# A change to a kernel

A Trainium2 kernel in raw Bass. Each change is traced through the code before it is run; then its result is given, and at the end why.

## The inputs

From the reference program:

~~~python
kernel_name = 'mk_decoder_preln_d1_seqx_r4_61b5e3'
~~~

The reference program's inputs, by name, type and shape:

~~~text
x: float32 [16, 256, 256]
ctx_1024: float32 [16, 256, 256]
L0_attn_Wk: float32 [256, 256]
L0_attn_bk: float32 [256]
L0_attn_Wv: float32 [256, 256]
L0_attn_bv: float32 [256]
L0_attn_Wq: float32 [256, 256]
L0_attn_bq: float32 [256]
L0_xattn_Wq: float32 [256, 1024]
L0_xattn_bq: float32 [1024]
L0_xattn_Wk: float32 [256, 1024]
L0_xattn_bk: float32 [1024]
L0_xattn_Wv: float32 [256, 1024]
L0_xattn_bv: float32 [1024]
L0_xattn_Wo: float32 [1024, 256]
L0_xattn_bo: float32 [256]
L0_ffn_W_up: float32 [64, 1024]
L0_ffn_A_up: float32 [64, 64, 32]
L0_ffn_B_up: float32 [64, 64, 32]
L0_ffn_scale_up: float32 [1]
L0_ffn_bias_up: float32 [4096]
L0_ffn_W_down: float32 [64, 4096]
L0_ffn_A_down: float32 [64, 32, 64]
L0_ffn_B_down: float32 [64, 32, 64]
L0_ffn_scale_down: float32 [1]
L0_ffn_bias_down: float32 [1024]
~~~

## The kernel

This version passes the check below. Parts that the changes do not touch are left out, as marked.

~~~python
import math
from contextlib import ExitStack
import numpy as np
import concourse.bass as bass
from concourse import mybir
F32 = mybir.dt.float32
I32 = mybir.dt.int32
U32 = mybir.dt.uint32
ALU = mybir.AluOpType
ACT = mybir.ActivationFunctionType
P = 128
BATCH, SEQ, DIM = 16, 256, 256
RT = SEQ // P
CT = DIM // P
HEADS, KEY = 16, 64
PAIRS = HEADS // 2
EXPERTS, TOPK = 64, 2
TOKENS = SEQ * DIM // 1024
D1, F1 = 32, 64
UP_TOK = P // D1
UP_GROUPS = TOKENS // UP_TOK
UP_PAIRS = UP_GROUPS // 2
DN_TOK = 8
DN_GROUPS = TOKENS // DN_TOK
DN_PAIRS = DN_GROUPS // 2
UP_SLOTS, DN_SLOTS = 4, 4
CHOOSERS = {"sync": {"up": range(0, 4), "dn": range(0)},
            "pool": {"up": range(4, 6), "dn": range(8, 16)},
            "dve": {"up": range(0), "dn": range(0, 4)},
            "act": {"up": range(6, 8), "dn": range(4, 8)}}
LAST_CHOOSERS = {"sync": {"up": range(0, 2), "dn": range(0, 0)},
                 "pool": {"up": range(2, 4), "dn": range(11, 16)},
                 "dve": {"up": range(4, 5), "dn": range(0, 5)},
                 "act": {"up": range(5, 8), "dn": range(5, 11)}}
HELD = 32
ROUTER_CUTS = 4
LN_EPS = 1e-5
BIG = 1.0e12
TOP = 3.0e38
SLOPES = [2.0 ** (-0.5 * (h + 1)) for h in range(HEADS)]
def at(b, per_batch, k):
    return b * per_batch + k
def after(eng, sem, value):
    if value > 0:
        eng.wait_ge(sem, value)
def spread(ap, axis, n):
    wide = ap.unsqueeze(axis)
    shape = list(wide.shape)
    shape[axis] = n
    return wide.to_broadcast(shape)
ORDER = """
weigh.1@3 exp.5@2 choose_pool.6@3 choose_pool.7@3 pv.3@2 pre.0@3 turn_a.4@2 catch_a.4@2 v_keep.3@2 f.2@1 keep_out.3@2
score.6@2 up.2@3 cumulate@1 choose_act.8@3 choose_act.9@3 x2_bias@3 load_ctx@1 turn_b.4@2 k.0@1 choose_sync.8@3
scale.5@2 catch_b.4@2 weigh.2@3 pre.1@3 mask.6@2 f_keep.2@1 product_q@1 choose_pool.8@3 choose_pool.9@3 pv.4@2
choose_sync.9@3 cross.1@1 lane.1@1 up.3@3 choose_sync.10@3 choose_act.10@3 exp.6@2 choose_sync.11@3 x1_bias@2 pre.2@3
turn_a.5@2 catch_a.5@2 k.1@1 turn_b.5@2 keep_out.4@2 weigh.3@3 choose_act.11@3 choose_act.12@3 scale.6@2 catch_b.5@2
up.4@3 pre.3@3 choose_pool.10@3 choose_act.13@3 score.7@2 choose_sync.12@3 choose_sync.13@3 choose_sync.14@3
choose_pool.11@3 choose_pool.12@3 choose_pool.13@3 weigh.4@3 pv.5@2 Q@1 k_keep.0@1 turn_a.6@2 keep_out.5@2 catch_a.6@2
# ... lines 59 to 65 stand in the diff
top_up@2 choose_pool.16@3 choose_pool.17@3 choose_pool.18@3 choose_pool.19@3 q.2@1 q.3@1 choose_dve.17@3 exp.0@1
scale.0@1 gap_up@2 q_keep.2@1 turn1 choose_dve.18@3 weights_up@2 turn_a.0@1 choose_act.17@3 score.1@1 q_keep.3@1
catch_a.0@1 dn_first.0@3 turn_b.0@1 mask.1@1 choose_act.18@3 choose_act.19@3 spread_up@2 v.0@1 dn_weigh.0@3 keep_up@2
choose_sync.0@2 xnT1 dn_second.0@3 exp.1@1 catch_b.0@1 choose_dve.19@3 score.2@1 dn_first.1@3 v_keep.0@1 scale.1@1
pv.0@1 y_keep.0@3 mask.2@1 dn_weigh.1@3 choose_sync.1@2 choose_sync.2@2 choose_act.0@2 choose_sync.3@2
choose_pool.20@3 choose_act.20@3 choose_act.21@3 choose_act.1@2 turn_a.1@1 choose_dve.20@3 f.0 dn_second.1@3
choose_act.2@2 score.3@1 exp.2@1 choose_act.3@2 choose_dve.21@3 choose_pool.21@3 dn_first.2@3 y_keep.1@3
choose_dve.22@3 scale.2@1 dn_weigh.2@3 catch_a.1@1 f_keep.0 keep_out.0@1 choose_pool.22@3 choose_act.4@2
choose_act.22@3 choose_dve.23@3 f.1 turn_b.1@1 catch_b.1@1 mask.3@1 choose_sync.4@2 choose_sync.5@2 choose_sync.6@2
choose_sync.7@2 f_keep.1 v.1@1 turn_a.2@1 pv.1@1 choose_pool.23@3 dn_second.2@3 choose_act.23@3 choose_pool.0@2
own_dve@2 exp.3@1 dn_first.3@3 score.4@1 y_keep.2@3 catch_a.2@1 turn_b.2@1 catch_b.2@1 dn_weigh.3@3 keep_out.1@1
v_keep.1@1 v.2@1 scale.3@1 dn_second.3@3 pv.2@1 choose_pool.1@2 turn_a.3@1 y_keep.3@3 mask.4@1 choose_pool.2@2
y_turn@3 choose_pool.3@2 own_act@2 choose_pool.4@2 final@3 store@3 choose_pool.5@2 v_keep.2@1 catch_a.3@1 exp.4@1
v.3@1 turn_b.3@1 cross.0 product_kv keep_out.2@1 lane.0 up.0@2 catch_b.3@1 weigh.0@2 score.5@1 up.1@2 choose_act.5@2
choose_act.6@2 choose_act.7@2 scale.4@1 mask.5@1
"""
DRAIN = """
pre.0@14 pv.3@15 turn_a.4@15 catch_a.4@15 keep_out.3@15 weigh.1@14 turn_b.4@15 catch_b.4@15 score.6@15 mask.6@15
exp.5@15 choose_act.8@14 up.2@14 exp.6@15 choose_pool.6@14 choose_pool.7@14 scale.5@15 pv.4@15 choose_pool.8@14
pre.1@14 turn_a.5@15 catch_a.5@15 weigh.2@14 v_keep.3@15 up.3@14 scale.6@15 weigh.3@14 turn_b.5@15 choose_act.9@14
catch_b.5@15 score.7@15 pre.2@14 choose_sync.8@14 choose_sync.9@14 choose_sync.10@14 choose_sync.11@14
choose_sync.12@14 x1_bias@15 mask.7@15 turn_a.6@15 choose_act.10@14 choose_pool.9@14 keep_out.4@15 choose_pool.10@14
exp.7@15 warm.0@15 choose_act.11@14 pv.5@15 choose_sync.13@14 up.4@14 scale.7@15 catch_a.6@15 keep_out.5@15
choose_act.12@14 choose_act.13@14 pre.3@14 turn_b.6@15 catch_b.6@15 choose_act.14@14 pv.6@15 keep_out.6@15
# ... lines 90 to 96 stand in the diff
choose_act.18@14 choose_act.19@14 spread_up@15 keep_up@15 dn_first.0@14 dn_weigh.0@14 dn_second.0@14 choose_dve.19@14
own_act@15 choose_act.0@15 choose_act.20@14 choose_dve.20@14 choose_act.1@15 choose_act.21@14 y_keep.0@14
choose_dve.21@14 choose_sync.0@15 choose_sync.1@15 choose_sync.2@15 choose_act.2@15 choose_pool.19@14 dn_first.1@14
dn_weigh.1@14 dn_second.1@14 y_keep.1@14 choose_dve.0@15 choose_dve.1@15 choose_dve.2@15 choose_dve.3@15
choose_pool.20@14 choose_pool.21@14 choose_sync.3@15 choose_act.22@14 choose_dve.22@14 choose_act.23@14
choose_act.3@15 choose_pool.22@14 dn_first.2@14 dn_weigh.2@14 warm.2@15 choose_dve.23@14 choose_pool.23@14
dn_second.2@14 y_keep.2@14 dn_first.3@14 choose_pool.0@15 warm.3@15 dn_weigh.3@14 choose_pool.1@15 dn_second.3@14
y_keep.3@14 choose_pool.2@15 choose_dve.4@15 choose_dve.5@15 choose_pool.3@15 warm.4@15 warm.5@15 warm.6@15 y_turn@14
final@14 choose_dve.6@15 choose_dve.7@15 up.0@15 weigh.0@15 up.1@15 pre.0@15 choose_pool.4@15 choose_pool.5@15
choose_pool.6@15 choose_pool.7@15 choose_sync.4@15 choose_sync.5@15 choose_sync.6@15 choose_sync.7@15 warm.7@15
weigh.1@15 choose_dve.8@15 choose_pool.8@15 choose_pool.9@15 store@14 warm.8@15 choose_sync.8@15 warm.9@15
choose_act.4@15 choose_act.5@15 up.2@15 warm.10@15 choose_act.6@15 choose_sync.9@15 choose_act.7@15 choose_act.8@15
choose_act.9@15 choose_act.10@15 choose_sync.10@15 weigh.2@15 pre.1@15 up.3@15 choose_act.11@15 choose_act.12@15
choose_act.13@15 choose_pool.10@15 weigh.3@15 pre.2@15 choose_pool.11@15 warm.11@15 warm.12@15 warm.13@15
choose_dve.9@15 up.4@15 choose_dve.10@15 choose_dve.11@15 warm.14@15 weigh.4@15 pre.3@15 choose_dve.12@15
choose_dve.13@15 choose_pool.12@15 choose_pool.13@15 choose_dve.14@15 choose_dve.15@15 choose_pool.14@15
choose_pool.15@15 choose_sync.11@15 warm.15@15 warm.16@15 up.5@15 pre.4@15 weigh.5@15 choose_act.14@15
# ... lines 114 to 120 stand in the diff
choose_dve.20@15 y_keep.0@15 choose_pool.18@15 choose_act.20@15 choose_pool.19@15 dn_first.1@15 dn_weigh.1@15
choose_act.21@15 choose_dve.21@15 choose_pool.20@15 choose_pool.21@15 dn_second.1@15 dn_first.2@15 choose_dve.22@15
y_keep.1@15 dn_weigh.2@15 choose_dve.23@15 choose_pool.22@15 choose_pool.23@15 warm.39@15 choose_act.22@15
choose_act.23@15 dn_second.2@15 y_keep.2@15 dn_first.3@15 dn_weigh.3@15 dn_second.3@15 y_keep.3@15 y_turn@15 final@15
store@15
"""
P_USERS = ("turn1", "f", "inverse", "turn2", "k", "v", "q")
F_USERS = ("ln3_turn", "up", "dn_first", "y_turn")
G_USERS = ("logits_up", "spread_up", "up", "router_dn", "spread_dn", "dn_second", "y_turn")
def chooser(name, layer, b):
    return (CHOOSERS if b < BATCH - 1 else LAST_CHOOSERS)[name][layer]
def made(name, layer, b, n):
    size = (UP_GROUPS, DN_GROUPS)[layer]
    return (b * size if chooser(name, ("up", "dn")[layer], 0) else 0) + n
def steps_in_order():
    order = []
    for word in ORDER.split():
        step, _, lag = word.partition("@")
        name, _, n = step.partition(".")
        order.append((name, int(n) if n else None, int(lag or 0)))
    for turn in range(BATCH + 1):
        for name, n, lag in order:
            if 0 <= turn - lag < BATCH:
                yield name, n, turn - lag
    for word in DRAIN.split():
        step, _, b = word.partition("@")
        name, _, n = step.partition(".")
        yield name, int(n) if n else None, int(b)
def run(steps):
    for name, n, b in steps_in_order():
        if name in steps:
            if n is None:
                steps[name](b)
            else:
                steps[name](b, n)
# ... lines 156 to 161 left out
def decoder_layer(nc, t, out):
    ctx = ExitStack()
    with ctx:
        def sb(name, shape, dt=F32):
            return ctx.enter_context(nc.sbuf_tensor(name, shape, dt))
        def sem(name):
            return ctx.enter_context(nc.semaphore(name))
# ... lines 169 to 175 left out
        wo = sb("wo", [P, PAIRS, DIM])
# ... lines 177 to 195 left out
        x1 = sb("x1", [P, RT, DIM])
        x1b = sb("x1b", [P, RT, DIM])
        x2 = sb("x2", [P, RT, DIM])
# ... lines 199 to 203 left out
        xn3T = sb("xn3T", [P, 4 * CT, TOKENS])
# ... lines 205 to 208 left out
        root, inv_root = sb("root", [P, RT]), sb("inv_root", [P, RT])
# ... lines 210 to 225 left out
        hT = sb("hT", [P, F1 // 2, TOKENS])
# ... lines 227 to 238 left out
        pm = [sb("pm_up", [P, UP_GROUPS * TOPK]), sb("pm_dn", [P, TOKENS])]
        offsets = [sb(f"offsets{i}", [1, TOKENS * TOPK], I32) for i in (0, 1)]
        SPREAD = 2 * TOKENS * TOPK
# ... lines 242 to 245 left out
        bnat = fourier[:, 4, 0:6].rearrange("p (j i) -> p j i", j=2)
        bv_wide = h[:, 0:PAIRS * P].rearrange("p (m n) -> p m n", m=PAIRS)
        bo_row = spare[0:1, 2048:2048 + DIM]
        def bank(name):
            return ctx.enter_context(nc.psum_tensor(name, [P, 512], F32))
        S0, S1, PT, X, P0, P1, F, G = (bank(n) for n in ("S0", "S1", "PT", "X", "P0", "P1", "F", "G"))
        S = [S0, S1]
        p_turns, f_turns, g_turns = turns_of(P_USERS, None), turns_of(F_USERS, ("up", UP_PAIRS)), turns_of(G_USERS, ("up", 0))
        fourier_tables, key_tables, attn_tables, ffn_tables = (
            sem("fourier_tables"), sem("key_tables"), sem("attn_tables"), sem("ffn_tables"))
        folded, folded_kept, bv_spread, bias_made, bq_made, vals_ones, exponents = (
            sem("folded"), sem("folded_kept"), sem("bv_spread"), sem("bias_made"), sem("bq_made"), sem("vals_ones"),
            sem("exponents"))
        x_loaded, ctx_loaded, out_stored = sem("x_loaded"), sem("ctx_loaded"), sem("out_stored")
        ln_stats = [sem(f"ln{i}_stats") for i in (1, 2, 3)]
        ln_moments = [sem(f"ln{i}_moments") for i in (1, 2, 3)]
        ln_rstd = [sem(f"ln{i}_rstd") for i in (1, 2, 3)]
        ln_done = [sem(f"ln{i}_done") for i in (1, 2, 3)]
        xn_turned, f_done, k_done, v_done, q_done = (
            sem("xn_turned"), sem("f_done"), sem("k_done"), sem("v_done"), sem("q_done"))
        p_kept, f_kept, g_kept = [sem("p0_kept"), sem("p1_kept")], sem("f_kept"), sem("g_kept")
        straight, crossed, lane_fixed = sem("straight"), sem("crossed"), sem("lane_fixed")
        summed, Q_ready = sem("summed"), sem("Q_ready")
        inverse_done, fpower_kept = sem("inverse_done"), sem("fpower_kept")
        fnorm_step, fscale_ready = sem("fnorm_step"), sem("fscale_ready")
        x1_done, x1_biased, x2_done = sem("x1_done"), sem("x1_biased"), sem("x2_done")
        scores_done, scores_masked, probs_ready = sem("scores_done"), sem("scores_masked"), sem("probs_ready")
        probs_turned, probsT_act, probsT_dve = sem("probs_turned"), sem("probsT_act"), sem("probsT_dve")
        rinv_ready, probs_scaled = sem("rinv_ready"), sem("probs_scaled")
        pv_done, pair_kept, wo_done = sem("pv_done"), sem("pair_kept"), sem("wo_done")
        xn3_turned, own_act, own_dve = sem("xn3_turned"), sem("own_act"), sem("own_dve")
        chosen = {name: [sem(f"chosen_{name}_up"), sem(f"chosen_{name}_dn")] for name in CHOOSERS}
# ... lines 278 to 283 stand in the diff
        gap_ready, route_step, route_ready = of_layers("gap_ready"), of_layers("route_step"), of_layers("route_ready")
        route_spread, pm_ready, offsets_ready = of_layers("route_spread"), of_layers("pm_ready"), of_layers("offsets_ready")
        first_done, second_done = of_layers("first_done"), of_layers("second_done")
        h_ready, y_turned = sem("h_ready"), sem("y_turned")
        FOURIER_LOADS = 6
        KEY_LOADS = 7
        ATTN_LOADS = 3
        FFN_LOADS = 10
        block = ctx.enter_context(nc.Block())
        def p_bank(name, n, b):
            turn, which = divmod(p_turns[name, n, b], 2)
            return (P0, P1)[which], p_kept[which], turn
        def wait_p(eng, name, n, b):
            _, kept, turn = p_bank(name, n, b)
            eng.wait_ge(kept, turn + 1)
        def wait_f(eng, name, n, b):
# ... lines 300 to 305 stand in the diff
            src = xn3T[il * D1:(il + 1) * D1, :, :].rearrange("j a (v h p) -> j h v p a", h=2, p=UP_TOK)
            return dst[:, k, il], src[:, 1 - half]
        def share_of(name, layer, b):
            units = chooser(name, layer, b)
            return units, units.start * (UP_GROUPS if layer == "up" else DN_GROUPS)
        def choosers_of(layer, b):
            return [name for name in CHOOSERS if chooser(name, layer, b)]
        def loaded(units):
            return 4 if 4 * len(units) <= HELD else 2
        def fetch_offsets(held, kind, c, n, name):
            layer, g, step = ("up", n, 2 * F1) if n < UP_GROUPS else ("dn", n - UP_GROUPS, 2 * D1)
            units, first = share_of(name, layer, c)
            ahead = loaded(units)
            if g % ahead:
                return
            first += g * len(units)
            values = nc.values_load_multi_w_load_instructions(
                offsets[layer == "dn"][0:1, first:first + ahead * len(units)], engines=[kind], min_val=0, max_val=(EXPERTS - 1) * step,
                skip_runtime_bounds_check_because="an index of one of 64 logits times the table's step")[1]
            for i, value in enumerate(values):
                later, unit = divmod(i, len(units))
                held[later, units[unit]] = value
        def choose_up(copy, held, g, units):
            v, half = divmod(g, 2)
            to = chosen_up[v % UP_SLOTS]
            for unit in units:
                n, k = divmod(unit, TOPK)
                row = (1 - half) * F1 + k * D1
                last = copy(to[row:row + D1, n * 2 * F1:(n + 1) * 2 * F1],
                            experts_up[k][:, bass.ds(held[g % loaded(units), unit], 2 * F1)])
            return last
        def choose_dn(copy, held, i, units):
            to = chosen_dn[i % DN_SLOTS]
            for unit in units:
                n, k = divmod(unit, TOPK)
                half, u = divmod(n, DN_TOK // 2)
                a, b = ((u * TOPK + k) * 2 + half) * D1, A_DN + (u * TOPK + k) * D1
                dst = to[half * F1:(half + 1) * F1, a:a + D1]
                dst = bass.AP(dst.tensor, dst.offset, [dst.ap[0], [b - a, 2], [1, D1]])
                src = experts_dn[:, bass.ds(held[i % loaded(units), unit], 2 * D1)]
                last = copy(dst, src.rearrange("p (m c) -> p m c", m=2))
            return last
        def choosing(eng, copy, kind, name):
            held = {}
            def choose(c, n):
# ... lines 351 to 353 left out
                if layer == 0:
                    after(eng, second_done[0], at(c, UP_PAIRS, n // 2 - UP_SLOTS + 1))
                    choose_up(copy, held[layer], n, chooser(name, "up", c)).then_inc(chosen[name][0], 1)
                else:
                    i = n - UP_GROUPS
                    after(eng, second_done[1], at(c, DN_PAIRS, (i - DN_SLOTS) // 2 + 1))
                    choose_dn(copy, held[layer], i, chooser(name, "dn", c)).then_inc(chosen[name][1], 1)
            held[0], held[1] = {}, {}
            return choose
        @block.sync
        def _(sp):
            for dst, src in ((wnat[:, 0], t["Wk"]), (wnat[:, 1], t["Wv"]), (wnat[:, 2], t["Wq"]), (dft, t["dft"])):
                sp.dma_start(dst, src.rearrange("(j p) c -> p j c", p=P)).then_inc(fourier_tables, 16)
            sp.dma_start(bnat, t["b_fourier"]).then_inc(fourier_tables, 16)
            sp.dma_start(ident[:, :], t["ident"]).then_inc(fourier_tables, 16)
            def load_x(f):
# ... lines 370 to 382 left out
            def choose(c, g):
                v, half = divmod(g, 2)
# ... lines 385 to 387 left out
                after(sp, second_done[0], at(c, UP_PAIRS, v - UP_SLOTS + 1))
                for unit in units:
                    n, k = divmod(unit, TOPK)
                    row = (1 - half) * F1 + k * D1
# ... lines 392 to 396 left out
            for dst, name in ((wk, "xWk"), (wo, "xWo")):
                sp.dma_start(dst[:, :, :], t[name].rearrange("(j p) c -> p j c", p=P)).then_inc(key_tables, 16)
            for dst, name in ((bq, "xbq"), (bk, "xbk"), (bv, "xbv"), (q_scale, "q_scale")):
                sp.dma_start(dst[:, :], t[name]).then_inc(key_tables, 16)
            sp.dma_start(bo_row, t["xbo"]).then_inc(key_tables, 16)
            sp.dma_start(idft[:, :, :], t["idft"].rearrange("(j p) c -> p j c", p=P)).then_inc(attn_tables, 16)
            for dst, name in ((wv, "xWv"), (wq, "xWq")):
                sp.dma_start(dst[:, :, :], t[name].rearrange("(j p) c -> p j c", p=P)).then_inc(attn_tables, 16)
            sp.dma_start(distance[:, :], t["distance"]).then_inc(ffn_tables, 16)
            for dst, name in ((r_up, "r_up"), (r_dn, "r_dn")):
                sp.dma_start(dst[:, :, :], t[name]).then_inc(ffn_tables, 16)
            for dst, name in ((experts_up[0], "experts_up"), (experts_up[1], "experts_up"), (experts_dn, "experts_dn"),
                              (bias_up[:, :], "bias_up"), (bias_dn[:, :], "bias_dn")):
                sp.dma_start(dst, t[name]).then_inc(ffn_tables, 16)
            sp.dma_start(scale_up[:, :], t["scale_up"].to_broadcast([P, 1])).then_inc(ffn_tables, 16)
            sp.dma_start(scale_dn[:, :], t["scale_dn"].to_broadcast([P, 1])).then_inc(ffn_tables, 16)
            run({"load_x": load_x, "load_ctx": load_ctx, "store": store, "choose_sync": choose})
            sp.wait_ge(out_stored, 16 * BATCH)
        @block.gpsimd
        def _(pool):
# ... lines 417 to 421 left out
            pool.memset(root[:, :], 0.5).then_inc(exponents, 1)
# ... lines 423 to 433 left out
            def fpower_root(f):
                pool.wait_ge(fpower_kept, at(f, 2, 2))
                pool.tensor_tensor(fnorm[:, :], fpower[:, :], root[:, :], ALU.pow).then_inc(fnorm_step, 1)
# ... lines 437 to 446 left out
                    wait_p(pool, "f", 2, f)
                    left, right = KV, qF
                pool.tensor_tensor(prodB[:, 0:256], left[:, 0:256], right[:, 256:512], ALU.mult).then_inc(crossed, 1)
                pool.tensor_tensor(prodB[:, 256:512], left[:, 256:512], right[:, 0:256], ALU.mult).then_inc(crossed, 1)
                pool.wait_ge(crossed, at(f, 4, 2 * k + 2))
            def lane(f, k):
                pool.wait_ge(straight, at(f, 2, k + 1))
                pool.wait_ge(crossed, at(f, 4, 2 * k + 2))
                to, zero = (0, 256) if k == 0 else (256, 0)
                pool.tensor_copy(prodB[0:1, to:to + 256], prodA[0:1, 256:512]).then_inc(lane_fixed, 1)
                pool.memset(prodB[0:1, zero:zero + 256], 0.0).then_inc(lane_fixed, 1)
                pool.wait_ge(lane_fixed, at(f, 6, 3 * k + 2))
                pool.memset(prodA[0:1, 256:512], 0.0).then_inc(lane_fixed, 1)
                pool.wait_ge(lane_fixed, at(f, 6, 3 * k + 3))
            def bias_x1(b):
                wait_p(pool, "inverse", None, b)
                pool.wait_ge(x1_done, b + 1)
                pool.wait_ge(bias_made, 1)
                after(pool, x2_done, at(b, 2, 0))
                pool.tensor_tensor(x1b[:, :, :], x1[:, :, :], spread(out_bias[:, :], 1, RT), ALU.add).then_inc(x1_biased, 1)
                pool.wait_ge(x1_biased, b + 1)
            def bias_x2(c):
                pool.wait_ge(ffn_tables, 16 * FFN_LOADS)
                pool.wait_ge(x2_done, at(c, 2, 2))
                after(pool, out_stored, at(c, 16, 0))
                pool.tensor_tensor(x2b[:, :, :], x2[:, :, :], spread(bias_dn[:, :], 1, RT), ALU.add).then_inc(x2_biased, 1)
                pool.wait_ge(x2_biased, c + 1)
            choose_units = choosing(pool, pool.tensor_copy, mybir.EngineType.Pool, "pool")
            def choose(c, n):
                choose_units(c, n)
                if n < UP_GROUPS:
# ... lines 478 to 484 stand in the diff
        @block.scalar
        def _(act):
            act.wait_ge(folded, 3)
            for i, s in enumerate((S0, S1, PT)):
                act.copy(wf[:, :, i, :], s[:, :].rearrange("p (j f) -> p j f", j=CT)).then_inc(folded_kept, 1)
            act.wait_ge(folded, 4)
            act.copy(bf[:, :, 0:3], P0[:, 0:8].rearrange("p (j i) -> p j i", j=2)[:, :, 0:3]).then_inc(folded_kept, 1)
            act.wait_ge(folded_kept, 4)
            def xnT_keep(f, k):
                bank, kept, _ = p_bank(("turn1", "turn2")[k - 1], None, f)
                act.wait_ge(xn_turned, at(f, 2, k))
                if k == 1:
                    after(act, q_done, at(f, 4, 0))
                else:
                    act.wait_ge(f_done, at(f, 3, 3))
                act.copy(xnT[:, :, :], bank[:, :].rearrange("p (c s) -> p c s", c=CT)).then_inc(kept, 1)
            def f_keep(f, i):
                dst = (kF, vF, qF)[i]
                bank, kept, _ = p_bank("f", i, f)
                act.wait_ge(f_done, at(f, 3, i + 1))
                act.activation(dst[:, 0:256], bank[:, 0:256], ACT.Identity, bias=bf[:, 0, i:i + 1])
                act.activation(dst[:, 256:512], bank[:, 256:512], ACT.Identity, bias=bf[:, 1, i:i + 1]).then_inc(kept, 1)
            def k_keep(f, r):
                bank, kept, _ = p_bank("k", r, f)
                act.wait_ge(k_done, at(f, 4, r + 1))
                after(act, scores_done, at(f, 16, 4 * r + 4 - 16))
                for i in range(2):
                    m = 2 * r + i
                    last = act.activation(kT[:, m, :], bank[:, i * 256:(i + 1) * 256], ACT.Identity, bias=bk[:, m:m + 1])
                last.then_inc(kept, 1)
            def v_keep(f, j):
                bank, kept, _ = p_bank("v", j, f)
                act.wait_ge(v_done, at(f, 4, j + 1))
                after(act, pv_done, at(f, 8, 2 * j + 2 - 8))
                act.copy(vals[:, :, 4 * j:4 * j + 4, :],
                         bank[:, :].rearrange("p (t h d) -> p t h d", t=RT, d=KEY)).then_inc(kept, 1)
            def q_keep(f, r):
                bank, kept, _ = p_bank("q", r, f)
                act.wait_ge(q_done, at(f, 4, r + 1))
                after(act, scores_done, at(f, 16, 4 * r + 4 - 16))
# ... lines 525 to 531 left out
            def power(f):
                bank, _, _ = p_bank("inverse", None, f)
                if f == 0:
                    act.wait_ge(folded, 5)
                    act.copy(out_bias[:, :], X[:, 0:DIM]).then_inc(bias_made, 1)
                act.wait_ge(inverse_done, at(f, 1, 1))
                for rt in range(RT):
                    cols = slice(rt * DIM, (rt + 1) * DIM)
                    act.activation(squares[:, cols], bank[:, cols], ACT.Square,
                                   accum_out=fpower[:, rt:rt + 1]).then_inc(fpower_kept, 1)
            def exp(b, s):
                for e in (2 * s, 2 * s + 1):
                    act.wait_ge(scores_masked, at(b, 32, 2 * e + 2))
                    for rt, (lo, hi) in enumerate(((0, 128), (128, 384))):
                        act.activation(probs[:, e % 4, lo:hi], probs[:, e % 4, lo:hi], ACT.Exp,
                                       bias=neg_max[:, e % 4, rt:rt + 1], scale=-1.0,
                                       accum_out=rsum[:, e % 4, rt:rt + 1]).then_inc(probs_ready, 1)
            def catch_a(b, s):
                act.wait_ge(probs_turned, at(b, 16, 2 * s + 1))
                after(act, pv_done, at(b, 8, s))
                act.copy(probsT[0][:, :], PT[:, 0:384]).then_inc(probsT_act, 1)
            def keep_out(b, m):
                act.wait_ge(pv_done, at(b, 8, m + 1))
                after(act, wo_done, at(b, 2, 0))
                act.copy(attnT[:, m, :], X[:, 0:256]).then_inc(pair_kept, 1)
            def ln3_keep(c):
                act.wait_ge(xn3_turned, at(c, 1, 1))
                after(act, own_dve, at(c, 8, 0))
                act.copy(xn3T[:, :, :].rearrange("p (r c) n -> p c n r", c=CT),
                         F[:, :].rearrange("p (c n r) -> p c n r", c=CT, r=4)).then_inc(f_kept, 1)
            def spread_tokens(c):
                wait_f(act, "ln3_turn", None, c)
                act.wait_ge(zeroed, 1 + DN_SLOTS)
                after(act, first_done[0], at(c, UP_PAIRS, 0))
                for n in (0, 1):
                    for il in range(4):
                        act.copy(*own_parts(n, il)).then_inc(own_act, 1)
            def gap_of(c, layer):
                act.wait_ge(gap_ready[layer], c + 1)
# ... lines 571 to 591 stand in the diff
            pe.wait_ge(fourier_tables, 16 * FOURIER_LOADS)
            for i, s in enumerate((S0, S1, PT)):
                for ct in range(CT):
                    for j in range(2):
                        mm = pe.matmul(s[:, ct * 256:(ct + 1) * 256], wnat[:, i, j, ct * P:(ct + 1) * P],
                                       dft[:, j, :], start=(j == 0), stop=(j == 1))
                mm.then_inc(folded, 1)
            for half in range(2):
                for j in range(2):
                    mm = pe.matmul(P0[:, 4 * half:4 * half + 3], dft[:, j, half * P:(half + 1) * P],
                                   bnat[:, j, :], start=(j == 0), stop=(j == 1))
            mm.then_inc(folded, 1)
            pe.wait_ge(folded_kept, 4)
            def make_bias():
                pe.wait_ge(bv_spread, 1)
                pe.wait_ge(vals_ones, 3)
                for m in range(PAIRS):
                    pe.matmul(X[:, 0:DIM], bv_wide[:, m, :], wo[:, m, :], start=(m == 0), stop=False)
                pe.matmul(X[:, 0:DIM], route_ones[F1:F1 + 1, :], bo_row, start=False, stop=True).then_inc(folded, 1)
            def take_p(name, n, f):
                bank, kept, turn = p_bank(name, n, f)
                after(pe, kept, turn)
                return bank
            def turn_xn(f, k):
                bank = take_p(("turn1", "turn2")[k], None, f)
                pe.wait_ge(ln_done[k], at(f, 2, 2))
                for ct in range(CT):
                    for rt in range(RT):
                        mm = pe.transpose(bank[:, ct * 256 + rt * P:ct * 256 + (rt + 1) * P],
                                          xn[:, rt, ct * P:(ct + 1) * P], ident[:, :])
                mm.then_inc(xn_turned, 1)
            def f_proj(f, i):
                bank = take_p("f", i, f)
                wait_p(pe, "turn1", None, f)
                for half in range(2):
                    for ct in range(CT):
                        mm = pe.matmul(bank[:, half * 256:(half + 1) * 256], wf[:, ct, i, half * P:(half + 1) * P],
# ... lines 629 to 652 left out
            def inverse(f):
# ... lines 654 to 658 left out
                for rt in range(RT):
                    for half in range(2):
                        mm = pe.matmul(bank[:, rt * 256:(rt + 1) * 256], Q[:, half * 256 + rt * P:half * 256 + (rt + 1) * P],
                                       idft[:, half, :], start=(half == 0), stop=(half == 1))
                mm.then_inc(inverse_done, 1)
            def q_proj(f, r):
                bank = take_p("q", r, f)
                pe.wait_ge(attn_tables, 16 * ATTN_LOADS)
                wait_p(pe, "turn2", None, f)
# ... lines 668 to 673 left out
            def score(b, m):
# ... lines 675 to 678 left out
                after(pe, scores_masked, at(b, 32, 4 * m))
# ... lines 680 to 692 left out
            def turn_a(b, m):
                if m > 0:
                    pe.wait_ge(probsT_dve, at(b, 8, m))
                else:
                    after(pe, x2_done, at(b, 2, 0))
# ... lines 698 to 716 left out
                mm.then_inc(pv_done, 1)
            def wo_proj(b, rt):
                to = (X, PT)[rt]
                if rt == 0:
                    pe.wait_ge(pair_kept, at(b, 8, 8))
                    pe.wait_ge(probsT_dve, at(b, 8, 8))
                for m in range(PAIRS):
                    mm = pe.matmul(to[:, 0:256], attnT[:, m, rt * P:(rt + 1) * P], wo[:, m, :],
                                   start=(m == 0), stop=(m == PAIRS - 1))
                mm.then_inc(wo_done, 1)
            def take_f(name, n, c):
                after(pe, f_kept, f_turns[name, n, c])
            def take_g(name, n, c):
                after(pe, g_kept, g_turns[name, n, c])
            def ln3_turn(c):
                take_f("ln3_turn", None, c)
                pe.wait_ge(ln_done[2], at(c, 2, 2))
                for ct in range(CT):
                    for rt in range(RT):
                        mm = pe.transpose(F[:, ct * 256 + rt * P:ct * 256 + (rt + 1) * P],
                                          xn3[:, rt, ct * P:(ct + 1) * P], ident[:, :])
                mm.then_inc(xn3_turned, 1)
            def logits_up(c):
                take_g("logits_up", None, c)
                wait_f(pe, "ln3_turn", None, c)
                pe.wait_ge(ffn_tables, 16 * FFN_LOADS)
                for r in range(UP_TOK):
                    for ct in range(CT):
                        n = r * CT + ct
                        mm = pe.matmul(G[0:F1, 0:EXPERTS], xn3T[:, r * CT + ct, :], r_up[:, n, :],
                                       start=(n == 0), stop=(n == 2 * UP_TOK - 1))
# ... lines 748 to 754 stand in the diff
                    to = o % 2 * F1
                    mm = pe.matmul(G[to:to + F1, 0:EXPERTS], hT[:, o, :], r_dn[:, o, :],
                                   start=(o < 2), stop=(o >= F1 // 2 - 2))
                if part == ROUTER_CUTS - 1:
                    mm.then_inc(parts_done, 1)
            def fold_logits(c):
                pe.wait_ge(parts_kept, at(c, 1, 1))
                if c == 0:
                    pe.wait_ge(fold_made, 1)
                pe.matmul(G[0:F1, EXPERTS:2 * EXPERTS], fold[:, :], parts[:, :], start=True, stop=True)\
                  .then_inc(logits_done[1], 1)
            def route_spreading(c, layer):
                take_g(("spread_up", "spread_dn")[layer], None, c)
                pe.wait_ge(route_ready[layer], at(c, 2, 2))
                pe.matmul(G[:, 128:384], route_ones[:, :], route_diag[layer][:, :], start=True, stop=True).then_inc(route_spread[layer], 1)
            def up(c, v):
                if v < UP_PAIRS:
                    take_f("up", v, c)
                    if v == 0:
                        pe.wait_ge(own_act, at(c, 8, 8))
                        pe.wait_ge(own_dve, at(c, 8, 8))
                    for name in choosers_of("up", c):
                        if name != "sync":
                            pe.wait_ge(chosen[name][0], made(name, 0, c, 2 * v + 2))
                    slot, before = v % UP_SLOTS, c * UP_PAIRS // UP_SLOTS
                    pe.wait_ge(brought[slot], 2 * 16 * (before * len(chooser("sync", "up", 0))
                                                        + (v // UP_SLOTS + 1) * len(chooser("sync", "up", c))))
                w = v - 1
                if w >= 0:
                    take_g("up", v, c)
                    wait_f(pe, "up", w, c)
                for p in range(UP_TOK):
                    m, a, b, one = v * UP_TOK + p, 2 * p * F1, (2 * p + 1) * F1, slice(p * F1, (p + 1) * F1)
                    halves = [slice(half * F1, (half + 1) * F1) for half in range(2)]
# ... lines 789 to 800 left out
            def dn_first(c, i):
                take_f("dn_first", i, c)
                if i == 0:
                    pe.wait_ge(h_ready, at(c, 2, 2))
# ... lines 805 to 807 left out
                for j in (0, 1):
                    g, slot = i + j * DN_PAIRS, (2 * i + j) % DN_SLOTS
                    for u in range(DN_TOK // 2):
                        for half in range(2):
                            rows = slice(half * F1, (half + 1) * F1)
# ... lines 813 to 844 left out
            run({"warm": keep_busy, "turn1": lambda f: turn_xn(f, 0), "turn2": lambda f: turn_xn(f, 1), "f": f_proj, "k": k_proj, "v": v_proj,
                 "inverse": inverse, "q": q_proj, "score": score, "turn_a": turn_a, "turn_b": turn_b, "pv": pv,
                 "wo": wo_proj, "ln3_turn": ln3_turn, "logits_up": logits_up, "spread_up": lambda c: route_spreading(c, 0),
                 "up": up, "router_dn": router_dn, "logits_dn": logits_dn, "fold": fold_logits,
                 "spread_dn": lambda c: route_spreading(c, 1), "dn_first": dn_first, "dn_second": dn_second, "y_turn": y_turn})
        @block.vector
        def _(dve):
            dve.wait_ge(fourier_tables, 16 * FOURIER_LOADS)
            dve.tensor_tensor(fold[:, :], ident[:, 0:F1], ident[:, F1:P], ALU.add).then_inc(fold_made, 1)
            def ln_moments_of(b, k, src, rts=range(RT)):
                for rt in rts:
                    dve.bn_stats(stats[:, k, rt, :], src[:, rt, :]).then_inc(ln_stats[k], 1)
# ... lines 857 to 859 left out
            def layernorm(b, k, src, dst, rts=range(RT)):
                if 0 in rts:
                    dve.wait_ge(ln_rstd[k], at(b, 2, 2))
                for rt in rts:
                    dve.tensor_scalar(dst[:, rt, :], src[:, rt, :], moments[:, k, rt, 0:1], rstd[:, k, rt:rt + 1],
# ... lines 865 to 868 left out
            def ln1(f):
                after(dve, xn_turned, at(f, 2, 0))
# ... lines 871 to 893 left out
            def residual1(f, rt):
                bank, kept, _ = p_bank("inverse", None, f)
                if rt == 0:
# ... lines 897 to 899 left out
                    after(dve, x1_biased, at(f, 1, 0))
                dve.scalar_tensor_tensor(x1[:, rt, :], bank[:, rt * 256:(rt + 1) * 256], fscale[:, rt:rt + 1],
                                         x[:, rt, :], ALU.mult, ALU.add).then_inc(x1_done if rt == 0 else kept, 1)
            def ln2_stats(f, rt):
# ... lines 904 to 907 left out
                ln_moments_of(f, 1, x1, [rt])
            def ln2(f, rt):
                if rt == 0:
                    dve.wait_ge(xn_turned, at(f, 2, 1))
                layernorm(f, 1, x1, xn, [rt])
            def mask(b, m):
                after(dve, probs_turned, at(b, 16, 2 * m - 2))
# ... lines 915 to 922 left out
            def catch_b(b, m):
                dve.wait_ge(probs_turned, at(b, 16, 2 * m + 2))
                after(dve, pv_done, at(b, 8, m))
# ... lines 926 to 935 left out
            def residual2(b, rt):
                dve.wait_ge(wo_done, at(b, 2, rt + 1))
                if rt == 0:
                    dve.wait_ge(x1_biased, at(b, 1, 1))
                    after(dve, x2_biased, at(b, 1, 0))
                dve.tensor_tensor(x2[:, rt, :], (X, PT)[rt][:, 0:256], x1b[:, rt, :], ALU.add).then_inc(x2_done, 1)
            def ln3_stats(c):
                dve.wait_ge(x2_done, at(c, 2, 2))
                ln_moments_of(c, 2, x2)
            def ln3(c):
                after(dve, xn3_turned, at(c, 1, 0))
                layernorm(c, 2, x2, xn3)
            def spread_tokens(c):
                wait_f(dve, "ln3_turn", None, c)
                dve.wait_ge(zeroed, 1 + DN_SLOTS)
                after(dve, first_done[0], at(c, UP_PAIRS, 0))
# ... lines 952 to 954 left out
            def keep_parts(c):
                dve.wait_ge(parts_done, at(c, 1, 1))
                after(dve, logits_done[1], c)
                dve.tensor_copy(parts[:, :], G[:, 0:EXPERTS]).then_inc(parts_kept, 1)
            def top(c, layer):
                step, router = ((2 * F1, "logits_up"), (2 * D1, "router_dn"))[layer]
# ... lines 961 to 970 left out
            def weights(c, layer):
# ... lines 972 to 979 left out
                eye = spread(ident[0:F1, 0:TOKENS], 2, TOPK)
                for half, val in enumerate((prob[layer], place[layer])):
                    n = TOKENS * TOPK
                    dve.tensor_tensor(route_diag[layer][0:F1, half * n:(half + 1) * n].rearrange("p (n k) -> p n k", k=TOPK), eye,
                                      spread(val[:, :], 1, TOKENS), ALU.mult).then_inc(route_ready[layer], 1)
            def keep_up(c):
# ... lines 986 to 992 left out
                for n in range(2 * TOPK):
                    half, k = divmod(n, TOPK)
                    rows = slice(n * D1, (n + 1) * D1)
                    dve.tensor_copy(pm[0][rows, :].rearrange("p (v n) -> p v n", n=UP_TOK),
                                    G[rows, 128:256].rearrange("p (v h n k) -> p h k v n", h=2, n=UP_TOK, k=TOPK)[:, 1 - half, k])\
                       .then_inc(pm_ready[0] if n < 2 * TOPK - 1 else g_kept, 1)
            def keep_dn(c):
# ... lines 1000 to 1002 left out
                for name in choosers_of("dn", c):
                    units, start = share_of(name, "dn", c)
                    to = offsets[1][:, start:start + DN_GROUPS * len(units)].rearrange("p (i j u) -> p i j u", j=2, u=len(units))
                    for half in range(2):
                        lo, hi = max(units.start, half * each), min(units.stop, (half + 1) * each)
                        if lo < hi:
                            last = dve.tensor_copy(to[:, :, :, lo - units.start:hi - units.start],
                                                   of[:, half, :, :, lo - half * each:hi - half * each])
                last.then_inc(offsets_ready[1], 1)
                for half in range(2):
                    rows = slice(half * F1, (half + 1) * F1)
                    dve.tensor_copy(pm[1][rows, :].rearrange("p (i j u) -> p i j u", j=2, u=each),
                                    G[rows, 128:256].rearrange("p (e j i u) -> p e i j u", e=2, j=2, u=each)[:, half])\
                       .then_inc(pm_ready[1] if half == 0 else g_kept, 1)
            def weigh(c, v):
# ... lines 1018 to 1021 left out
                after(dve, second_done[0], at(c, UP_PAIRS, v - 1))
# ... lines 1023 to 1026 left out
            def pre(c, v):
                dve.wait_ge(second_done[0], at(c, UP_PAIRS, v + 1))
                if v == 0:
                    after(dve, first_done[1], at(c, DN_PAIRS, 0))
# ... lines 1031 to 1035 left out
            def dn_weigh(c, i):
# ... lines 1037 to 1040 left out
                after(dve, second_done[1], at(c, DN_PAIRS, i))
# ... lines 1042 to 1045 left out
            def y_keep(c, i):
                dve.wait_ge(second_done[1], at(c, DN_PAIRS, i + 1))
                if i == 0:
                    after(dve, y_turned, at(c, 1, 0))
# ... lines 1050 to 1059 left out
            run({"ln1_stats": ln1_stats, "ln1": ln1, "product_kv": product_kv, "cumulate": cumulate, "product_q": product_q,
                 "Q": spectrum, "x1": residual1, "ln2_stats": ln2_stats, "ln2": ln2, "mask": mask, "catch_b": catch_b,
                 "scale": scale, "x2": residual2, "ln3_stats": ln3_stats, "ln3": ln3, "own_dve": spread_tokens,
                 "top_up": lambda c: top(c, 0), "weights_up": lambda c: weights(c, 0), "keep_up": keep_up,
                 "part": keep_parts, "top_dn": lambda c: top(c, 1), "weights_dn": lambda c: weights(c, 1), "keep_dn": keep_dn,
                 "weigh": weigh, "pre": pre, "dn_weigh": dn_weigh, "y_keep": y_keep, "final": final,
                 "choose_dve": choosing(dve, dve.tensor_copy, mybir.EngineType.DVE, "dve")})
def constants():
# ... lines 1068 to 1070 left out
    half = (-1.0) ** n
    dft = np.concatenate([np.cos(angle), -np.sin(angle)], 1)
    dft[:, P] = half
    inv = np.concatenate([2.0 * np.cos(angle), -2.0 * np.sin(angle)], 1)
    inv[:, 0] = 1.0
    inv[:, P] = half
# ... lines 1077 to 1114 left out
~~~

## The check

Each version is built for the chip and then run in the instruction-level simulator with its race detector on. The run must end, and the outputs must be finite and agree with the reference within bounds. A version can fail by a data race, a semaphore race, a deadlock, NaN or inf, wrong values, a read of memory that it has not written, or a refusal by the build. The simulator fills memory that was never written with NaN and refuses most reads of bytes that still belong to an earlier tile. The race detector takes semaphore waits and drains, with what follows from them, as order. Queue order serves between TensorE's matmuls and transposes, except in the row-tile case below; on another engine it does not order a compute instruction's write after an earlier compute instruction's read, whatever the distance. It also counts as data races, when nothing orders them, two engines on one PSUM bank and 32-partition quadrant, reads included; two matmuls from different row tiles of one tiling mode into one bank and quadrant; and two Pool instructions in which different Q7 cores both read or both write the same 16 partitions, the cores being counted from each operand's start partition. A wait on an engine's compute instruction covers its earlier compute instructions. Most reads of SBUF or PSUM bytes last written under another tensor's name are refused, padding included.

## Change 1, to the kernel above

~~~diff
--- before.py
+++ after.py
@@ -59,7 +59,7 @@
 mask.7@2 exp.7@2 k_keep.1@1 choose_act.14@3 up.5@3 weigh.5@3 choose_sync.15@3 turn_b.6@2 catch_b.6@2 inverse@1 pre.4@3
 up.6@3 pv.6@2 power@1 scale.7@2 turn_a.7@2 catch_a.7@2 pre.5@3 choose_pool.14@3 choose_act.15@3 keep_out.6@2 weigh.6@3
 choose_pool.15@3 k.2@1 turn_b.7@2 catch_b.7@2 up.7@3 k_keep.2@1 pv.7@2 pre.6@3 weigh.7@3 keep_out.7@2 up.8@3 pre.7@3
-root@1 x1.0@1 ln2_stats.0@1 wo.0@2 wo.1@2 x1.1@1 gelu@3 ln2_stats.1@1 ln2_root@1 load_x ln2.0@1 ln2.1@1 k.3@1 turn2@1
+root@1 x1.0@1 ln2_stats.0@1 wo.0@2 wo.1@2 x1.1@1 gelu@3 hT_act@3 hT_pool@3 ln2_stats.1@1 ln2_root@1 load_x ln2.0@1 ln2.1@1 k.3@1 turn2@1
 x2.0@2 x2.1@2 ln3_stats@2 k_keep.3@1 ln3_root@2 ln1_stats ln1_root ln3@2 xnT2@1 router_dn@3 logits_dn.0@3
 logits_dn.1@3 logits_dn.2@3 logits_dn.3@3 part@3 fold@3 ln1 top_dn@3 gap_dn@3 weights_dn@3 ln3_turn@2 q.0@1 q.1@1
 q_keep.0@1 spread_dn@3 keep_dn@3 score.0@1 ln3_keep@2 mask.0@1 choose_dve.16@3 q_keep.1@1 logits_up@2 choose_act.16@3
@@ -90,7 +90,7 @@
 choose_pool.11@14 turn_a.7@15 catch_a.7@15 choose_act.15@14 weigh.4@14 up.5@14 choose_pool.12@14 weigh.5@14
 choose_pool.13@14 choose_pool.14@14 choose_pool.15@14 x2_bias@14 pre.4@14 turn_b.7@15 catch_b.7@15 up.6@14 weigh.6@14
 pre.5@14 pv.7@15 choose_sync.14@14 choose_sync.15@14 up.7@14 pre.6@14 weigh.7@14 up.8@14 pre.7@14 keep_out.7@15
-wo.0@15 gelu@14 x2.0@15 wo.1@15 x2.1@15 ln3_stats@15 ln3_root@15 ln3@15 router_dn@14 logits_dn.0@14 logits_dn.1@14
+wo.0@15 gelu@14 hT_act@14 hT_pool@14 x2.0@15 wo.1@15 x2.1@15 ln3_stats@15 ln3_root@15 ln3@15 router_dn@14 logits_dn.0@14 logits_dn.1@14
 logits_dn.2@14 logits_dn.3@14 part@14 fold@14 top_dn@14 gap_dn@14 weights_dn@14 ln3_turn@15 spread_dn@14 keep_dn@14
 choose_pool.16@14 choose_pool.17@14 choose_pool.18@14 warm.1@15 choose_dve.16@14 choose_dve.17@14 ln3_keep@15
 choose_act.16@14 choose_dve.18@14 choose_act.17@14 logits_up@15 top_up@15 gap_up@15 weights_up@15 own_dve@15
@@ -114,7 +114,7 @@
 choose_act.15@15 warm.17@15 choose_sync.12@15 choose_sync.13@15 up.6@15 warm.18@15 warm.19@15 choose_sync.14@15
 pre.5@15 choose_sync.15@15 weigh.6@15 up.7@15 weigh.7@15 pre.6@15 up.8@15 x2_bias@15 warm.20@15 warm.21@15 warm.22@15
 warm.23@15 warm.24@15 warm.25@15 warm.26@15 warm.27@15 warm.28@15 warm.29@15 warm.30@15 warm.31@15 warm.32@15
-warm.33@15 pre.7@15 gelu@15 warm.34@15 warm.35@15 warm.36@15 warm.37@15 warm.38@15 router_dn@15 logits_dn.0@15
+warm.33@15 pre.7@15 gelu@15 hT_act@15 hT_pool@15 warm.34@15 warm.35@15 warm.36@15 warm.37@15 warm.38@15 router_dn@15 logits_dn.0@15
 logits_dn.1@15 logits_dn.2@15 logits_dn.3@15 part@15 fold@15 top_dn@15 gap_dn@15 weights_dn@15 spread_dn@15 keep_dn@15
 choose_pool.16@15 choose_pool.17@15 choose_act.16@15 choose_dve.16@15 choose_act.17@15 choose_dve.17@15
 choose_act.18@15 dn_first.0@15 choose_dve.18@15 choose_act.19@15 choose_dve.19@15 dn_weigh.0@15 dn_second.0@15
@@ -278,6 +278,7 @@
         brought = [sem(f"brought{i}") for i in range(UP_SLOTS)]
         zeroed, x2_biased = sem("zeroed"), sem("x2_biased")
         fold_made, parts_done, parts_kept, hT_ready = sem("fold_made"), sem("parts_done"), sem("parts_kept"), sem("hT_ready")
+        hT_pooled = sem("hT_pooled")
         def of_layers(name):
             return [sem(f"{name}_up"), sem(f"{name}_dn")]
         logits_done, top_found, gap_exp = of_layers("logits_done"), of_layers("top_found"), of_layers("gap_exp")
@@ -300,6 +301,9 @@
             eng.wait_ge(f_kept, f_turns[name, n, b] + 1)
         def wait_g(eng, name, n, b):
             eng.wait_ge(g_kept, g_turns[name, n, b] + 1)
+        def hT_parts(half, oh):
+            src = h[half * F1:(half + 1) * F1, :].rearrange("p (n h o) -> p h o n", h=2, o=F1 // 2)[:, oh]
+            return hT[oh * F1:(oh + 1) * F1, :, half * TOKENS // 2:(half + 1) * TOKENS // 2], src
         def own_parts(n, il):
             half, k = divmod(n, TOPK)
             dst = own[n * D1:(n + 1) * D1, :].rearrange("j (v p k a i) -> j k i v p a", v=UP_PAIRS, p=UP_TOK, k=TOPK, i=4)
@@ -478,7 +482,12 @@
                     pool.wait_ge(chosen["pool"][0], made("pool", 0, c, n + 1))
                 else:
                     pool.wait_ge(chosen["pool"][1], made("pool", 1, c, n - UP_GROUPS + 1))
-            run({"choose_pool": choose,
+            def turn_tokens(c):
+                after(pool, parts_done, c)
+                pool.wait_ge(h_ready, at(c, 2, 2))
+                for oh in range(2):
+                    pool.tensor_copy(*hT_parts(1, oh)).then_inc(hT_pooled, 1)
+            run({"choose_pool": choose, "hT_pool": turn_tokens,
                  "x1_bias": bias_x1, "x2_bias": bias_x2, "cross": cross, "lane": lane, "root": fpower_root,
                  "ln1_root": lambda f: deviation(f, 0), "ln2_root": lambda f: deviation(f, 1),
                  "ln3_root": lambda c: deviation(c, 2)})
@@ -571,21 +580,19 @@
                 act.activation(egap[layer][:, :], gap[layer][:, :], ACT.Exp).then_inc(gap_exp[layer], 1)
             def gelu(c):
                 wait_g(act, "up", UP_PAIRS, c)
-                after(act, parts_done, c)
-                for half in range(2):
-                    for oh in range(2):
-                        src = h[half * F1:(half + 1) * F1, :].rearrange("p (n h o) -> p h o n", h=2, o=F1 // 2)[:, oh]
-                        dst = hT[oh * F1:(oh + 1) * F1, :, half * TOKENS // 2:(half + 1) * TOKENS // 2]
-                        act.activation(dst, src, ACT.Gelu).then_inc(hT_ready, 1)
                 cols = UP_PAIRS // 2 * UP_TOK * F1
-                act.wait_ge(hT_ready, at(c, 4, 4))
                 for i in range(2):
                     part = slice(i * cols, (i + 1) * cols)
                     act.activation(h[:, part], h[:, part], ACT.Gelu).then_inc(h_ready, 1)
+            def turn_tokens(c):
+                after(act, parts_done, c)
+                act.wait_ge(h_ready, at(c, 2, 2))
+                for oh in range(2):
+                    act.copy(*hT_parts(0, oh)).then_inc(hT_ready, 1)
             run({"xnT1": lambda f: xnT_keep(f, 1), "xnT2": lambda f: xnT_keep(f, 2), "f_keep": f_keep, "k_keep": k_keep,
                  "v_keep": v_keep, "q_keep": q_keep, "power": power, "exp": exp, "catch_a": catch_a, "keep_out": keep_out,
                  "ln3_keep": ln3_keep, "own_act": spread_tokens, "gap_up": lambda c: gap_of(c, 0),
-                 "gap_dn": lambda c: gap_of(c, 1), "gelu": gelu,
+                 "gap_dn": lambda c: gap_of(c, 1), "gelu": gelu, "hT_act": turn_tokens,
                  "choose_act": choosing(act, act.copy, mybir.EngineType.Activation, "act")})
         @block.tensor
         def _(pe):
@@ -748,7 +755,8 @@
                 mm.then_inc(logits_done[0], 1)
             def router_dn(c):
                 take_g("router_dn", None, c)
-                pe.wait_ge(hT_ready, at(c, 4, 4))
+                pe.wait_ge(hT_ready, at(c, 2, 2))
+                pe.wait_ge(hT_pooled, at(c, 2, 2))
             def logits_dn(c, part):
                 size = F1 // 2 // ROUTER_CUTS
                 for o in range(part * size, (part + 1) * size):
~~~

### Trace

1. The diff, hunk by hunk.
- ORDER line 62: `hT_act@3 hT_pool@3` are added directly after `gelu@3`.
- DRAIN, two hunks: the same two steps follow `gelu@14` and `gelu@15`.
- A new semaphore `hT_pooled` is declared.
- A new helper `hT_parts(half, oh)` returns (dst in `hT`, src in `h`), with the index expressions of the old gelu.
- Pool gets `turn_tokens`: it waits on `parts_done` and `h_ready`, then makes two `tensor_copy` of `hT_parts(1, oh)`, each adding 1 to `hT_pooled`.
- ScalarE `gelu` loses the four Gelu writes into `hT`, the `parts_done` wait and the `hT_ready` wait. A new `turn_tokens` copies `hT_parts(0, oh)` and adds 1 to `hT_ready` each time.
- TensorE `router_dn` waits for `hT_ready` ≥ 2c+2 and `hT_pooled` ≥ 2c+2.

2. Values. Before, `hT` = Gelu(h) was read from the raw `h`, and `h` was then turned into Gelu(h) in place. Now the in-place Gelu runs first and `hT` receives plain copies. Does the in-place Gelu cover every column that is copied? TOKENS = 256·256/1024 = 64, UP_TOK = 4, UP_GROUPS = 16, UP_PAIRS = 8. `cols` = 4·4·64 = 1024, and two parts give columns 0..2047 on all 128 partitions. The source pattern `(n h o)` with h=2, o=32 must give n = 32 to match the destination's TOKENS/2 = 32 columns, so the row of `h` holds 32·2·32 = 2048 elements. All are covered, and Gelu is applied once on each path.

3. Shapes and partitions of the four copies, each [64, 32, 32] fp32:
- ScalarE (0,0): reads `h` partitions 0–63, writes `hT` partitions 0–63, tokens 0–31.
- ScalarE (0,1): reads `h` 0–63, writes `hT` 64–127, tokens 0–31.
- Pool (1,0): reads `h` 64–127, writes `hT` 0–63, tokens 32–63.
- Pool (1,1): reads `h` 64–127, writes `hT` 64–127, tokens 32–63.

Together they fill `hT`. The two engines write disjoint token columns. All operands are in SBUF, so the ban on Pool touching PSUM is not met. A Pool copy whose input and output start on different partitions occurs in `choose_up`, from `experts_up[k]` to `to[row:row + D1]`; the allocation of `experts_up` is left out, and the Trainium skill does not say that the shift is refused.

4. Counts. `h_ready` gets 2 per batch, so the waits are 2 for c=0, 16 for c=7 and 32 for c=15. Each value is reached only by the second Gelu of batch c, because both increments come from ScalarE. `hT_ready` and `hT_pooled` each get 2 per batch, with waits of 2, 16 and 32. Each has one incrementing engine, and batch c+1 cannot increment before `parts_done` ≥ c+1, which follows `router_dn(c)`. No wait can be met by the wrong increment.

5. Presence in the schedule. Turns run 0..16, so lag 3 serves batches 0..13 in ORDER, and DRAIN names 14 and 15. Both new steps appear in all three places, after `gelu` and before `router_dn`. Can a wait cycle form? `hT_pool(c)` waits on `gelu(c)` and on `logits_dn.3(c-1)`, both earlier in the single global order. `router_dn(c)` waits on steps earlier than itself. Every new wait points backwards, which rules out a deadlock.

6. Read of `h` after the in-place Gelu. Both engines run `wait_ge(h_ready, at(c, 2, 2))` before copying, including ScalarE against its own write. That line orders the read after the write.

7. Write of `hT` after TensorE's reads of the previous batch. Both copies are behind `after(..., parts_done, c)`; `parts_done` is incremented by the last `logits_dn` matmul of each batch. For c=0 there is no earlier reader. For c=15 the wait is 15. Closed on both engines.

8. The removed wait `act.wait_ge(hT_ready, at(c, 4, 4))` kept the in-place Gelu from overwriting `h` before the four reads. The reads now come after it. Do they finish before batch c+1 writes `h`? The printed part of `pre` has `after(dve, first_done[1], at(c, DN_PAIRS, 0))` at v == 0; its write is left out. `first_done[1]` belongs to `dn_first(c)`, which TensorE issues after `router_dn(c)`, and `router_dn(c)` waited for both `hT_ready` and `hT_pooled`. The chain covers the copies. `gelu(c+1)` follows through `wait_g(act, "up", UP_PAIRS, c)`. The removed `parts_done` wait in `gelu` guarded `hT` only, and it moved with the writes.

9. The two Pool copies against each other. The loop is

`for oh in range(2): pool.tensor_copy(*hT_parts(1, oh)).then_inc(hT_pooled, 1)`

with no wait between the trips. The Trainium skill, "GPSIMD Engine Reference", states that consecutive Pool instructions are no barrier between the Q7 cores: a core begins the next instruction once its own share is done. The check flags different cores that both read or both write the same 16 partitions, counting cores from each operand's start partition. Reads: both sources start at partition 64, so partitions 64–79 fall to core 0 in both, 80–95 to core 1, and so on; the same core reads the same block. Writes: partitions 0–63 in the first copy and 64–127 in the second, so no block is shared. Counted per operand, the pair does not conflict.

10. Pool neighbours after the copies. The other Pool steps end with a wait on their own increment: `pool.wait_ge(x1_biased, b + 1)`, `pool.wait_ge(x2_biased, c + 1)`, `pool.wait_ge(crossed, ...)`, `pool.wait_ge(lane_fixed, ...)`, and `choose` waits on `chosen["pool"]`. `turn_tokens` has no wait on `hT_pooled`. What does Pool run next? After `hT_pool@3` in ORDER comes `ln2_root@1`, that is `deviation(f, 1)`, whose body is left out. Its inputs are statistics from `ln2_stats.1@1`, which follows `x1.1@1` on VectorE. No printed wait in that chain depends on `hT_pooled`; the first waiter is `router_dn@3`, later in the order. So `deviation` can be in flight with the copies.

11. Do their partitions meet under different cores? The statistics are per row: `rstd[:, k, rt:rt + 1]` and `moments[:, k, rt, 0:1]` are used against 128-partition tiles, and `root`, `inv_root` are [P, RT]. An instruction on them starts at partition 0, so core 4 reads and writes partitions 64–79. The copies read `h` 64–79 with core 0, and copy (1,1) writes `hT` 64–79 with core 0. The check's rule names the same 16 partitions and does not ask for the same bytes. Different cores both read partitions 64–127, and both write them, with no semaphore between. The first instance is turn 3: `hT_pool(0)` followed by `ln2_root(2)`. In DRAIN, `hT_pool@14` is followed by `ln3_root@15` in the same way.

12. Neighbours before the copies. The preceding Pool step is `root@1`; `fpower_root` ends on the `pow` with `fnorm_step`, with its remainder left out. The wait on `h_ready` is no wait on Pool's own work, so this is a second possible pair of the same kind.

13. Weighing. Values, counts, schedule and the cross-engine order on `h` and `hT` close. The open point is step 11: two Pool copies that read from partition 64 with no closing wait, next to full-width Pool instructions. The body of `deviation` is not printed, and a drain there would close it, but no printed line orders the pair. The forecast is a data race between Q7 cores, first met at batch 0 of `hT_pool`.

Verdict before the run: it fails with a data race (chance of passing: 22 in 100).

### Result

The version failed with a data race.

~~~text
RaceCondition: Serialization hazard (Pool instruction with Q7 core 0 reading SBUF partitions 64-79 then Pool instruction with Q7 core 4 reading SBUF partitions 64-79): the earlier instruction is Pool instruction #100 and engine Pool is only synchronized with Pool instructions through #98 when the current instruction issues; two Q7 cores both reading, or both writing, the same 16 SBUF partitions at the same time can corrupt data and hang the Pool engine (seen on trn2 hardware). Make the Pool engine wait for the earlier instruction's completion before it issues the current one.
Earlier instruction:
I-6181 :  PL TensorCopy out=[dt.float32@hT_set+131104:[[2048, 64], [64, 32], [1, 32]]] in=[dt.float32@h_set+131104:[[2048, 64], [1, 32], [64, 32]]]  update:S[hT_pooled]++1
Current instruction:
I-6183 :  PL TensorScalarPtr wait:S[ln2_moments]>=6 out=[dt.float32@var_eps_set+2:[[6, 128], [1, 2]]] in=[dt.float32@moments_set+5:[[12, 128], [2, 2]], 0.00001] op0=AluOpType.add reverse0=False op1=AluOpType.bypass reverse1=False apply_transpose=False is_tensor_scalar_addr=False is_scalar_tensor_tensor=False is_tensor_tensor_scan=False negate_second_output=False  update:S[ln2_rstd]++1
~~~

## Trying a fix

Step 11 found it. Pool #100 is copy (1,1): offset 131104 is 64·2048+32 in both `h` and `hT`, so core 0 reads partitions 64-79. `ln2_root` reads `moments` from partition 0, giving core 4 those partitions. Synchronization reaches only #98; Pool must wait for `hT_pooled`.

~~~diff
--- before.py
+++ after.py
@@ -488,4 +488,5 @@
                 for oh in range(2):
                     pool.tensor_copy(*hT_parts(1, oh)).then_inc(hT_pooled, 1)
+                pool.wait_ge(hT_pooled, at(c, 2, 2))
             run({"choose_pool": choose, "hT_pool": turn_tokens,
                  "x1_bias": bias_x1, "x2_bias": bias_x2, "cross": cross, "lane": lane, "root": fpower_root,
~~~

Only Pool increments `hT_pooled`, twice per batch, so the threshold 2c+2 completes both copies before any later Pool step, in `ORDER` and in both `DRAIN` places. The wait depends on earlier work and adds no cycle. The pair before the copies, after `fpower_root`, was not reported at batch 0, so its left-out ending likely waits. A hidden fault elsewhere on `h` or `hT` is the small remaining risk. Chance of passing: 90 in 100.

The patched version passed the check.

The run confirms that the closing wait orders both copies before the next Pool step; the patched version was not run on a chip. It cures the fault and keeps the split of the copies, giving up the overlap of Pool's copies with the next Pool step. The forecast's "its left-out ending likely waits" guesses at left-out lines: the pass shows no flagged pair before the copies, not what orders it. No other printed place needs mending.

## Why change 1 failed

The deciding rule is the check's, repeated in the message: two Pool instructions whose different cores both read or both write the same 16 partitions need a wait or an explicit drain between them, even on different tensors. Before the change ScalarE made the four writes that fill `hT`, so Pool had no such copies and the reported pair did not exist. The message says such a pair can corrupt data and hang Pool on trn2.

The trace in hindsight. Steps 10 and 11 decided it, and both hold on the pair reported.

One claim goes beyond the printed lines, step 10: "The other Pool steps end with a wait on their own increment". The printed part of `fpower_root` ends on the `pow` with none and its remainder is left out, as step 12 notes; the body of `deviation` is not printed either.

Steps 8, 11 and 12 rested on left-out lines. The message shows that nothing before I-6183 in `deviation` orders the pair. The patched version adds no wait before the copies and passes, so step 12's second pair is ordered or does not conflict. It also keeps step 3's partition shift and step 9's unwaited pair, both accepted by build and simulator only.

To carry over. When a change adds or moves a Pool instruction, count the Q7 cores from the start partition of each operand and compare them with the Pool instructions before and after it that can still be in flight with it. Where different cores both read or both write the same 16 partitions, even in different tensors, check that a wait by Pool or an explicit drain of Pool covers the completion of the earlier instruction before the later one issues; the wait may be on its own semaphore or on one that follows from it.
